# First sweep over the adjacency: mixing direct fp32 products with hi/lo split products, reordering each row's tiles, and moving all remainders to the Vector engine

A Trainium2 kernel in raw Bass, reviewed for correctness before it was run.

## The reference

~~~python
import numpy as np
import jax
import jax.numpy as jnp
def _softmax(x, axis=-1):
    return jax.nn.softmax(x, axis=axis)
def _gelu(x):
    return jax.nn.gelu(x, approximate=True)
def _silu(x):
    return jax.nn.silu(x)
def _sigmoid(x):
    return jax.nn.sigmoid(x)
def _layernorm(x, axis=-1, eps=1e-05):
    m = jnp.mean(x, axis=axis, keepdims=True)
    v = jnp.var(x, axis=axis, keepdims=True)
    return (x - m) / jnp.sqrt(v + eps)
def _scatter_add(tgt, idx, src, axis=0):
    return tgt.at[idx].add(src)
def _segment_sum(src, seg, n):
    return jax.ops.segment_sum(src, seg, n)
kernel_name = 'mk_adj_resnorm_d4_adj_r2_9172c1'
def setup_inputs(seed: int=0):
    np.random.seed(seed)
    _w = jnp.asarray
    def _rec_inputs():
        import jax
        import jax.numpy as jnp
        _gk = jax.random.key(seed)
        x = -0.000929 + 1 * jax.random.normal(jax.random.fold_in(_gk, 1), (4096, 128), jnp.float32)
        _w = (1.0 + jnp.arange(4096, dtype=jnp.float32)) ** (-0.5)
        _w = _w / _w.mean()
        _pij = jnp.clip(0.00390625 * _w[:, None] * _w[None, :], 0.0, 1.0)
        _a = jax.random.uniform(jax.random.fold_in(_gk, 2), (4096, 4096)) < _pij
        _a = jnp.logical_or(_a, jnp.eye(4096, dtype=bool))
        _af = _a.astype(jnp.float32)
        _af = _af * jax.random.uniform(jax.random.fold_in(_gk, 3), (4096, 4096), jnp.float32, 0.05, 1)
        adj = _af
        return (x, adj)
    x, adj = _rec_inputs()
    def _L0_gnn_setup():
        import jax, jax.numpy as jnp
        import numpy as np
        N = 4096
        F_IN = 128
        F_OUT = 128
        key = jax.random.key(seed)
        k1, k2, k3, k4, k5 = jax.random.split(key, 5)
        x = jax.random.normal(k1, (N, F_IN), dtype=jnp.float32)
        adj = jax.random.uniform(k2, (N, N), dtype=jnp.float32)
        kernel = jax.random.normal(k3, (F_IN, F_OUT), dtype=jnp.float32) * 0.05
        bias = jax.random.normal(k4, (F_OUT,), dtype=jnp.float32) * 0.05
        beta = jax.random.uniform(k5, (N,), dtype=jnp.float32)
        return {'x': x, 'adj': adj, 'kernel': kernel, 'bias': bias, 'beta': beta}
    _L0_gnn_all = _L0_gnn_setup()
    _L0_gnn_in = {k: v for k, v in _L0_gnn_all.items() if k in ('kernel', 'bias', 'beta')}
    del _L0_gnn_all
    def _L1_gnn_setup():
        import jax, jax.numpy as jnp
        import numpy as np
        N, D_IN, F1, F2, D_OUT = (5000, 128, 20, 20, 128)
        def _gcn(h, adj, W, b):
            return adj @ (h @ W) + b
        key = jax.random.key(seed)
        ks = jax.random.split(key, 8)
        x = jax.random.normal(ks[0], (N, D_IN), dtype=jnp.float32)
        adj = jax.random.uniform(ks[1], (N, N), dtype=jnp.float32)
        def glorot(k, fi, fo):
            s = 1.0 / np.sqrt(fi)
            return jax.random.uniform(k, (fi, fo), dtype=jnp.float32, minval=-s, maxval=s)
        W1 = glorot(ks[2], D_IN, F1)
        b1 = jnp.zeros((F1,), jnp.float32)
        W2 = glorot(ks[3], F1, F2)
        b2 = jnp.zeros((F2,), jnp.float32)
        W3 = glorot(ks[4], F2, D_OUT)
        b3 = jnp.zeros((D_OUT,), jnp.float32)
        return {'x': x, 'adj': adj, 'W1': W1, 'b1': b1, 'W2': W2, 'b2': b2, 'W3': W3, 'b3': b3}
    _L1_gnn_all = _L1_gnn_setup()
    _L1_gnn_in = {k: v for k, v in _L1_gnn_all.items() if k in ('W1', 'b1', 'W2', 'b2', 'W3', 'b3')}
    del _L1_gnn_all
    def _L2_gnn_setup():
        import jax, jax.numpy as jnp
        import numpy as np
        OVERFLOW_MARGIN = 1e-08
        N, D, OUT = (4096, 128, 128)
        key = jax.random.key(seed)
        k1, k2, k3 = jax.random.split(key, 3)
        values = jax.random.normal(k1, (N, D), dtype=jnp.float32)
        adjacency = jax.random.uniform(k2, (N, N), dtype=jnp.float32)
        W = jax.random.normal(k3, (D, OUT), dtype=jnp.float32) * 0.05
        b = jnp.zeros((OUT,), dtype=jnp.float32)
        return {'values': values, 'adjacency': adjacency, 'W': W, 'b': b}
    _L2_gnn_all = _L2_gnn_setup()
    _L2_gnn_in = {k: v for k, v in _L2_gnn_all.items() if k in ('W', 'b')}
    del _L2_gnn_all
    def _L3_gnn_setup():
        import jax, jax.numpy as jnp
        import numpy as np
        N = 4096
        D = 128
        def _xavier(key, shape):
            fan_in, fan_out = shape
            limit = float(np.sqrt(6.0 / (fan_in + fan_out)))
            return jax.random.uniform(key, shape, jnp.float32, -limit, limit)
        key = jax.random.key(seed)
        kH, kA, k1, k2, k3, k4 = jax.random.split(key, 6)
        return {'H': jax.random.normal(kH, (N, D), jnp.float32), 'adj': jax.random.uniform(kA, (N, N), jnp.float32), 'W_l': _xavier(k1, (D, D)), 'W_r': _xavier(k2, (D, D)), 'W_h': _xavier(k3, (D, D)), 'W_g': _xavier(k4, (D, D)), 'gamma': jnp.zeros((1,), jnp.float32)}
    _L3_gnn_all = _L3_gnn_setup()
    _L3_gnn_in = {k: v for k, v in _L3_gnn_all.items() if k in ('W_l', 'W_r', 'W_h', 'W_g', 'gamma')}
    del _L3_gnn_all
    return {'x': x, 'adj': adj, 'L0_gnn_kernel': _L0_gnn_in['kernel'], 'L0_gnn_bias': _L0_gnn_in['bias'], 'L0_gnn_beta': _L0_gnn_in['beta'], 'L1_gnn_W1': _L1_gnn_in['W1'], 'L1_gnn_b1': _L1_gnn_in['b1'], 'L1_gnn_W2': _L1_gnn_in['W2'], 'L1_gnn_b2': _L1_gnn_in['b2'], 'L1_gnn_W3': _L1_gnn_in['W3'], 'L1_gnn_b3': _L1_gnn_in['b3'], 'L2_gnn_W': _L2_gnn_in['W'], 'L2_gnn_b': _L2_gnn_in['b'], 'L3_gnn_W_l': _L3_gnn_in['W_l'], 'L3_gnn_W_r': _L3_gnn_in['W_r'], 'L3_gnn_W_h': _L3_gnn_in['W_h'], 'L3_gnn_W_g': _L3_gnn_in['W_g'], 'L3_gnn_gamma': _L3_gnn_in['gamma']}
def reference(x, adj, L0_gnn_kernel, L0_gnn_bias, L0_gnn_beta, L1_gnn_W1, L1_gnn_b1, L1_gnn_W2, L1_gnn_b2, L1_gnn_W3, L1_gnn_b3, L2_gnn_W, L2_gnn_b, L3_gnn_W_l, L3_gnn_W_r, L3_gnn_W_h, L3_gnn_W_g, L3_gnn_gamma):
    import jax
    import jax.numpy as jnp
    def _L0_gnn_ref(x, adj, kernel, bias, beta):
        import jax, jax.numpy as jnp
        import numpy as np
        N = 4096
        F_IN = 128
        F_OUT = 128
        inv_deg = 1.0 / (jnp.sum(adj, axis=1) + beta)
        agg = adj @ x + beta[:, None] * x
        out = inv_deg[:, None] * agg @ kernel + bias
        return out
    def _L1_gnn_ref(x, adj, W1, b1, W2, b2, W3, b3):
        import jax, jax.numpy as jnp
        import numpy as np
        N, D_IN, F1, F2, D_OUT = (5000, 128, 20, 20, 128)
        def _gcn(h, adj, W, b):
            return adj @ (h @ W) + b
        h = jax.nn.relu(_gcn(x, adj, W1, b1))
        h = jax.nn.relu(_gcn(h, adj, W2, b2))
        h = jax.nn.relu(_gcn(h, adj, W3, b3))
        return jax.nn.relu(h + x)
    def _L2_gnn_ref(values, adjacency, W, b):
        import jax, jax.numpy as jnp
        import numpy as np
        OVERFLOW_MARGIN = 1e-08
        N, D, OUT = (4096, 128, 128)
        fc_sc = values @ W + b
        d = jnp.sum(adjacency, axis=1)
        d_inv_sqrt = 1.0 / (jnp.sqrt(d) + OVERFLOW_MARGIN)
        laplacian = adjacency * d_inv_sqrt[:, None] * d_inv_sqrt[None, :]
        return laplacian @ fc_sc
    def _L3_gnn_ref(H, adj, W_l, W_r, W_h, W_g, gamma):
        import jax, jax.numpy as jnp
        import numpy as np
        N = 4096
        D = 128
        def _xavier(key, shape):
            fan_in, fan_out = shape
            limit = float(np.sqrt(6.0 / (fan_in + fan_out)))
            return jax.random.uniform(key, shape, jnp.float32, -limit, limit)
        H_l = H @ W_l
        H_r = H @ W_r
        S = H_l @ H_r.T
        beta = jax.nn.softmax(S, axis=-1)
        B = beta @ H
        O = B @ W_h @ W_g
        return adj @ H + gamma * O
    x = _layernorm(x + _L0_gnn_ref(x, adj, L0_gnn_kernel, L0_gnn_bias, L0_gnn_beta), axis=-1)
    x = _layernorm(x + _L1_gnn_ref(x, adj, L1_gnn_W1, L1_gnn_b1, L1_gnn_W2, L1_gnn_b2, L1_gnn_W3, L1_gnn_b3), axis=-1)
    x = _layernorm(x + _L2_gnn_ref(x, adj, L2_gnn_W, L2_gnn_b), axis=-1)
    x = _layernorm(x + _L3_gnn_ref(x, adj, L3_gnn_W_l, L3_gnn_W_r, L3_gnn_W_h, L3_gnn_W_g, L3_gnn_gamma), axis=-1)
    return x
_drawn_inputs = setup_inputs
def setup_inputs(seed=0):
    import zlib
    import numpy as np
    out = dict(_drawn_inputs(seed))
    spreads = {'L1_gnn_b1': (0.0, 0.1),
     'L1_gnn_b2': (0.0, 0.8),
     'L1_gnn_b3': (0.0, 0.8),
     'L2_gnn_b': (0.0, 0.1)}
    factors = {'L0_gnn_beta': 8.0}
    for name, (base, spread) in spreads.items():
        noise = np.random.default_rng([zlib.crc32(name.encode()), seed]).standard_normal(out[name].shape)
        drawn = base * np.exp(spread * noise) if base else spread * noise
        out[name] = jnp.asarray(drawn.astype(out[name].dtype))
    for name, factor in factors.items():
        out[name] = (out[name] * factor).astype(out[name].dtype)
    return out
~~~

## The kernel before

This version passed the check below.

Parts that the change does not touch are left out, as marked.

~~~python
from contextlib import ExitStack
import numpy as np
from collections import namedtuple
import concourse.bass as bass
from concourse import mybir
F32 = mybir.dt.float32
F32R = mybir.dt.float32r
ALU = mybir.AluOpType
ACT = mybir.ActivationFunctionType
AX_X = mybir.AxisListType.X
P = 128
N = 4096
D = 128
H = 20
HA = H + 1
NB = N // P
CB = 4
CW = CB * P
NC = NB // CB
GB = 2
NG = NB // GB
TW = GB * CW
NSWEEP = 6
NARROW = (1, 2, 3)
FLAT = (0, 1, 2, 3)
S4, S5 = 4, 5
RAW = 8
HL = 4
XP = 4
EPS = 1e-5
SQRT_GUARD = 1e-8
GQ = N // CW
KP = NB // 2
PW = 2 * CW
NT = GQ * KP
SUB_AT = 18
EXP_AT = 19
LAG = 21
RING = 22
SPLIT = tuple(range(1, KP, 2))
NSPLIT = len(SPLIT)
STAGES = {
# ... lines 43 to 50 left out
ORDER = (tuple(range(NC)), tuple(reversed(range(NC))), tuple(range(NC)), tuple(reversed(range(NC))))
AHEAD = (1, 2, 2)
LATE = (0, 1, 2, 3)
FILL = {4: (4, 5), 5: (5,)}
KEPT = tuple((c, c + 1) if c + 1 < NC else (c, c - 1) for c in range(NC))
Item = namedtuple("Item", "d h kept fused seq")
def row(s, r):
    return ORDER[s][r] if s in FLAT else r
def joined(s, c, d):
    return s < len(AHEAD) and used(s, c, d) and ORDER[s].index(c) - ORDER[s].index(d) >= AHEAD[s]
def used(s, c, d):
    return s == 0 or not joined(s - 1, c, d)
def held(s, c, d):
    return d in KEPT[c] and not (s == 0 and c in LATE)
def order_of(s, c):
    mine = [d for d in range(NC) if used(s, c, d) and not (s == 1 and d in FILL.get(c, ()))]
    if s == 0:
        last = [d for d in mine if c > 0 and d in KEPT[c] and d != c - 1] + [d for d in mine if d == c - 1]
    else:
        last = [d for d in (c + 1, c - 1, c) if d in mine and d in KEPT[c]]
        if s == 1:
            mine.reverse()
    mine = [d for d in mine if d not in last] + last
    newest = ORDER[s - 1][-1] if s > 0 else None
    if s > 0 and c in ORDER[s][:2]:
        mine = [d for d in mine if d != newest] + [d for d in mine if d == newest]
    if s in (1, 2) and c == ORDER[s][2]:
        mine = {1: [6, 7], 2: [1, 0, 3, 2]}[s]
    return mine
def plan():
    items, seq = {}, 0
    for s in FLAT:
        for r, c in enumerate(ORDER[s]):
            here = []
            for d in order_of(s, c):
                for h in range(CB // GB):
                    streamed = not held(s, c, d)
                    here.append(Item(d, h, not streamed, joined(s, c, d), seq if streamed else None))
                    seq += streamed
            items[s, r] = here
    return items, seq
ITEMS, T_WIDE = plan()
PLAIN = [[n for n, i in enumerate(ITEMS[0, c]) if not i.fused] for c in range(NC)]
POOL_LO = ((1, 2, 4, 6, 7, 9, 11, 12, 14), (0, 2, 3, 5, 7, 8, 10, 12, 13, 15), (0, 2, 4, 6, 8, 10, 11, 13, 15),
           (0, 2, 4, 6, 8, 10, 12, 14), (0, 2, 4, 6, 8, 10, 12, 14), (0, 3, 6, 9, 12, 15), (1, 5, 9, 13), (1, 5, 9, 13))
def first_counts():
    split, joint, at = {}, {}, 0
    for c in range(NC):
        for n, i in enumerate(ITEMS[0, c]):
            at += 1
            split[c, n] = at
            if i.fused and i.h == 1:
                at += 1
                joint[c, n - 1] = joint[c, n] = at
    return split, joint, at
SPLIT_AT, JOINT_AT, BASE_0 = first_counts()
T_FIRST = sum(not i.kept for c in range(NC) for i in ITEMS[0, c])
def sums_through(c, n):
    return sum(len(PLAIN[q]) - 1 for q in range(c)) + max(PLAIN[c].index(n), 1)
def lo_through(c, n):
    by_pool = n in POOL_LO[c]
    return by_pool, sum((m in POOL_LO[q]) == by_pool for q in range(c + 1) for m in range(NG) if (q, m) <= (c, n))
DVE_LO = sum(m not in POOL_LO[c] for c in range(NC) for m in range(NG))
STORES = [(s, r) for s in FLAT for r in range(NC) if any(i.fused for i in ITEMS[s, r])]
def row_end(s, r):
    return [(q, t) for q, t in sorted(ITEMS) if q == 0 or ITEMS[q, t][-1].kept].index((s, r)) + 1
def stored(s, c):
    return STORES.index((s, ORDER[s].index(c))) + 1 if (s, ORDER[s].index(c)) in STORES else 0
def same_bank(s, r):
    return max((n + 1 for n, (q, t) in enumerate(STORES) if (q, t) < (s, r) and t % 2 == r % 2), default=0)
def build(nc, adj_s, x_dram, beta_in, ident_in, comb_in, w, out):
    with ExitStack() as ctx:
        def sb(name, shape, dt=F32, on=ctx):
            return on.enter_context(nc.sbuf_tensor(name, shape, dt))
        def bank(name):
            return ctx.enter_context(nc.psum_tensor(name, [P, CW], F32))
# ... lines 127 to 216 left out
        acc01 = ctx.enter_context(nc.psum_tensor("acc01", [P, PW], F32))
        acc = [acc01[:, 0:CW], acc01[:, CW:PW]]
        rs01 = ctx.enter_context(nc.psum_tensor("rs01", [P, PW], F32))
        e0, e1 = bank("e0"), bank("e1")
        e23 = ctx.enter_context(nc.psum_tensor("e23", [P, PW], F32))
        e2, e3 = e23[:, 0:CW], e23[:, CW:PW]
        ahead = [rs01[:, 0:CW], rs01[:, CW:PW]]
        free_banks = (e0, e1)
        def sem(name):
            return ctx.enter_context(nc.semaphore(name))
        past_wait = sem("past_wait")
        first_in = sem("first_in")
        const_in, memset_done, out_done = sem("const_in"), sem("memset_done"), sem("out_done")
        x_in = [sem(f"x_in{i}") for i in range(XP)]
        raw_in = [sem(f"raw_in{i}") for i in range(RAW)]
        res_in = sem("res_in")
        x_hi_done, x_lo_done = sem("x_hi_done"), sem("x_lo_done")
        lo_pool_done = sem("lo_pool_done")
        sums_done = sem("sums_done")
        fill_mm, fill_done = sem("fill_mm"), sem("fill_done")
        hi_done, lo_done, pe_tile, pe_acc, sum_done = sem("hi_done"), sem("lo_done"), sem("pe_tile"), sem("pe_acc"), sem("sum_done")
        st_hi_done, st_lo_done = sem("st_hi_done"), sem("st_lo_done")
        st5_hi_done, st5_lo_done = sem("st5_hi_done"), sem("st5_lo_done")
        late_in = [sem(f"late_in{c}") for c in LATE]
        S = {k: sem(f"s_{k}") for k in STAGES}
        (wt_mm, wt_done, wt_mean, wt_scaled, wt_centred, qk_mm, qk_done, q_mm, q_hi_done,
         q_lo_done, k_hi_done, k_lo_done, v1_done, vh_done, vl_done, s_mm, s_copied, s_maxed,
         folded, mt_mm, m4_done, diag_done, row_mm, subbed, exped, ph_done, pl_done, pv_mm,
         bt_done, out_mm, lrec_done, lg_done, o1_done, o2_done, sa_done, ga_done, mva_done, fin_ve,
         fin_std, fin_rc, fin_nmr, fin_x, fin_xa, fin_xp, l_mm) = (sem(n) for n in (
# ... lines 247 to 257 left out
        def over_blocks(ap, n=CB):
            return ap.unsqueeze(1).broadcast_to([P, n, D])
        def chunks(eng, step):
            for s in range(NSWEEP):
                if s in FLAT:
# ... lines 263 to 267 left out
                with eng.Fori(0, (NC - 2) // 2) as i:
                    step(s, i * 2 + 2, 0)
                    step(s, i * 2 + 3, 1)
        def first(c):
            return isinstance(c, int) and c == 0
        def before(s, c):
            return (s - 1, NC - 1) if first(c) else (s, c - 1)
        def wide_no(s, c, g):
            return c * NG + ((s - S4) * NC * NG + g)
        def tile_no(s, c, g):
            return BASE_0 - T_FIRST + T_WIDE + wide_no(s, c, g)
        def hi_no(s, c, g):
            return NC * NG + wide_no(s, c, g)
        def lo_no(s, c, g):
            return DVE_LO + wide_no(s, c, g)
        def ring_through(seq):
            return BASE_0 - T_FIRST + seq + 1
        def group_no(s, c, g):
            return NG - 1 - g if s == S4 and first(c) else g
        def slot_no(s, c, g):
            return (T_WIDE + g) % RAW
        def landed(s, c, g):
            return c * (16 * NG // RAW) + 16 * ((T_WIDE + (s - S4) * NC * NG + g) // RAW + 1)
        def wait_slot(sp, s, c, g):
            if s == S4 and first(c) and g < RAW:
                sp.wait_ge(pe_tile, ring_through(T_WIDE - RAW + g))
            else:
                sp.wait_ge(lo_done, lo_no(s, c, g) - (RAW - 1))
        def wait_ring(sp, seq):
            t = seq - RAW
            if t < 0:
                return
            for c in range(NC):
                for n, i in enumerate(ITEMS[0, c]):
                    if i.seq == t:
                        wait_lo(sp, c, n)
                        if i.fused:
                            sp.wait_ge(pe_tile, JOINT_AT[c, n])
                        else:
                            sp.wait_ge(sum_done, sums_through(c, n))
                        return
            sp.wait_ge(pe_tile, ring_through(t))
        def wait_lo(eng, c, n):
            by_pool, count = lo_through(c, n)
            eng.wait_ge(lo_pool_done if by_pool else lo_done, count)
        def wait_row(eng, s, r):
            if s > 0 and not ITEMS[s, r][-1].kept:
                eng.wait_ge(pe_tile, ring_through(ITEMS[s, r][-1].seq))
            else:
                eng.wait_ge(pe_acc, row_end(s, r))
        def kept_tile(c, d, h):
            n = 2 * KEPT[c].index(d) + h
            region, base = {7: (kept_v, 0), 6: (kept_s, 0), 5: (kept_l, 0), 4: (kept_t, 0), 3: (kept_t, 4),
                            2: (kept_e, 0), 1: (kept_late, 0), 0: (kept_x, 0)}[c]
            return region[:, base + n, :]
        def tile_of(s, r, i):
            return kept_tile(row(s, r), i.d, i.h) if i.kept else raw[:, i.seq % RAW, :]
        def wait_tile(eng, s, r, i):
            c = row(s, r)
            if not i.kept:
                eng.wait_ge(raw_in[i.seq % RAW], 16 * (i.seq // RAW + 1))
            elif s == 0:
                eng.wait_ge(res_in, 64 * (c - len(LATE) + 1))
            elif s == 1 and c in LATE:
                eng.wait_ge(late_in[c], 64)
        def group(t, g):
            return t[:, g * GB * D:(g + 1) * GB * D]
# ... lines 335 to 354 left out
        TURNED = {r: [q for q in range(NC) if (q + 1 if q > 3 else q + 2) == r] for r in range(NC)}
        S4_PREPARED = {0: 2, 1: 1, 14: 0}
        LN_PARTS = ((0, 16), (16, 24), (24, NB))
        LN_SCALES = (NT - 34, NT - 4)
        POOL_LN = {NT - 53: (0, 3), NT - 51: (3, 6), NT - 49: (6, 9), NT - 47: (9, 12), NT - 45: (12, 14), NT - 43: (14, 16),
                   NT - 15: (16, 18), NT - 13: (18, 20), NT - 11: (20, 22), NT - 9: (22, 24)}
        LN_LAST = (NB - 2 * CB, NB - 3, NB)
        RESULT = ((0, 9, "fin_xp", 1), (9, 16, "fin_xp", 2), (16, 24, "fin_xp", 3), LN_LAST[:2] + ("fin_x", 1),
# ... lines 363 to 384 left out
        def h_blocks(s, c):
            if s == 2:
                return blocks(cols(h_b, c, CB * H))
            return blocks(cols(h_a, c, CB * HA))[:, :, 0:H]
        def alone(eng):
            eng.sem_inc(past_wait, 1)
        def wait_h(eng, s, d):
            eng.wait_ge(S["uw"], done("uw", s, ORDER[s].index(d)))
        block = ctx.enter_context(nc.Block())
        @block.sync
        def _(sp):
            def tile(c, g):
                return rows(adj_s, c * NG + g)
            def rows(t, n):
                return t[n] if isinstance(n, int) else t[bass.ds(n, 1)].rearrange("a p n -> (a p) n")
            def load_kept(c):
                if c > len(LATE):
                    sp.wait_ge(res_in, 64 * (c - len(LATE)))
                for d in KEPT[c]:
                    for h in range(2):
                        sp.dma_start(kept_tile(c, d, h), tile(c, 2 * d + h)).then_inc(res_in, 16)
            def load_late():
                sp.wait_ge(pe_acc, NC)
                for c in reversed(LATE):
                    for d in KEPT[c]:
                        for h in range(2):
                            sp.dma_start(kept_tile(c, d, h), tile(c, 2 * d + h)).then_inc(late_in[c], 16)
            def flat(s, r):
                c = row(s, r)
                if s == 0 and c not in LATE:
                    load_kept(c)
                for n, i in enumerate(ITEMS[s, r]):
                    g = 2 * i.d + i.h
                    if s == 0 and c == 0 and n % (NG // XP) == 0:
                        part_no = g * XP // NG
                        sp.dma_start(cols(x, part_no, NB * D // XP),
                                     cols(x_dram, part_no, NB * D // XP)).then_inc(x_in[part_no], 16)
                    if i.kept:
                        continue
                    if i.seq == first_of_1 + RAW:
                        load_late()
                    wait_ring(sp, i.seq)
                    sp.dma_start(raw[:, i.seq % RAW, :], tile(c, g)).then_inc(raw_in[i.seq % RAW], 16)
            first_of_1 = min(i.seq for r in range(NC) for i in ITEMS[1, r] if not i.kept)
            def step(s, c, par):
# ... lines 430 to 432 left out
                for g in range(NG):
                    wait_slot(sp, s, c, g)
                    k = slot_no(s, c, g)
                    sp.dma_start(raw[:, k, :], tile(c, group_no(s, c, g))).then_inc(raw_in[k], 16)
            chunks(sp, step)
            for a, b, by, count in RESULT:
                sp.wait_ge({"fin_x": fin_x, "fin_xa": fin_xa, "fin_xp": fin_xp}[by], count)
                sp.dma_start(out[:, a * D:b * D], v[:, a * D:b * D]).then_inc(out_done, 16)
            sp.wait_ge(out_done, 16 * len(RESULT))
        @block.gpsimd
        def _(pool):
            pool.wait_ge(first_in, 16 * len(consts_first))
            pool.wait_ge(x_in[0], 16)
            def keep_old_x(s, c):
                if s == 5:
                    if first(c):
                        pool.wait_ge(S["resid"], done("resid", 4, NC - 1))
                    else:
                        pool.wait_ge(S["xfin"], done("xfin", 5, c) - 1)
                        pool.wait_ge(S["mm1"], done("mm1", 5, c) - 1)
                    pool.wait_ge(S["xw"], done("xw", 4, NC - 1))
                else:
                    if not (s == 0 and first(c)):
                        pool.wait_ge(S["resid"], done("resid", s, c) - 1)
                        pool.wait_ge(S["xw"], done("xw", s, c) - 1)
                alone(pool)
                if s == 0 and first(c):
                    pool.wait_ge(const_in, n_const)
                if s == 0:
                    nc.gpsimd.tensor_tensor(blocks(xb[:, :]), blocks(cols(x, c)), over_blocks(bias0[:, :]),
                                            ALU.add).then_inc(S["xb"], 1)
                else:
                    nc.gpsimd.tensor_copy(xb[:, :], cols(x, row(s, c))).then_inc(S["xb"], 1)
            def stationary5_lo(d):
                pool.wait_ge(st5_hi_done, d + 1)
                nc.gpsimd.tensor_tensor(cols(st5_lo, d), cols(x, d), cols(st5_hi, d).bitcast(F32),
                                        ALU.subtract).then_inc(st5_lo_done, 1)
            def remainder(c, n):
                u = c * NG + n
                pool.wait_ge(hi_done, u + 1)
                nc.gpsimd.tensor_tensor(t_lo[:, u % HL, :], tile_of(0, c, ITEMS[0, c][n]),
                                        t0_hi[:, u % HL, :].bitcast(F32), ALU.subtract).then_inc(lo_pool_done, 1)
            def first_row(c):
                for n in range(NG):
                    if n == 1 and c > 0:
                        if c == 1:
                            for part in range(1, XP):
                                pool.wait_ge(x_in[part], 16)
                        keep_old_x(0, c - 1)
                    if n == 5:
                        if c > 0:
                            pool.wait_ge(pe_acc, c)
                            alone(pool)
                        nc.gpsimd.tensor_tensor(blocks(bx[:, :]), blocks(cols(x, c)), spread(cols(beta, c, CB)),
                                                ALU.mult).then_inc(S["bx"], 1)
                    if n == 13 and c > 0:
                        pool.wait_ge(S["norm"], done("norm", 0, c - 1))
                        alone(pool)
                        nc.gpsimd.tensor_copy(cols(x, c - 1), xn[:, :]).then_inc(S["xw"], 1)
                    if n in POOL_LO[c]:
                        remainder(c, n)
            def step(s, c, par):
                if s == 0:
                    first_row(c)
                    return
                ps, pc = before(s, c)
                if s == S4 and not (isinstance(c, int) and c < 2):
                    stationary5_lo(c - 2)
                if s == S5 and first(c):
                    stationary5_lo(NC - 2)
                if ps in STAGES["xb"]:
                    keep_old_x(ps, pc)
                if ps in STAGES["xw"]:
                    pool.wait_ge(S["norm"], done("norm", ps, pc))
                    alone(pool)
                    nc.gpsimd.tensor_copy(cols(x, row(ps, pc)), xn[:, :]).then_inc(S["xw"], 1)
                if s == S5 and first(c):
                    stationary5_lo(NC - 1)
            chunks(pool, step)
            keep_old_x(5, NC - 1)
            def keys_lo(c):
                pool.wait_ge(k_hi_done, c + 1)
                nc.gpsimd.tensor_tensor(cols(k_lo, c - 1), cols(v, c), cols(k_hi, c - 1).bitcast(F32),
                                        ALU.subtract).then_inc(k_lo_done, 1)
            def add_one(j):
                part = cols(x, j, 2 * CW)
# ... lines 519 to 521 left out
            def normalise_first(a, b):
                pool.wait_ge(fin_nmr, 1 if b <= LN_PARTS[0][1] else 2)
                for n in range(a, b):
                    i = nc.gpsimd.tensor_scalar(block_of(v, n), block_of(xf, n), rstd_a[:, n:n + 1],
# ... lines 526 to 528 left out
            def weights_lo(n):
                m = split_no(n)
                pool.wait_ge(ph_done, m + 1)
                nc.gpsimd.tensor_tensor(ring_lo[:, n % RING, :], slot(n), p_hi[:, m % 2, :].bitcast(F32),
                                        ALU.subtract).then_inc(pl_done, 1)
            pool.wait_ge(pe_tile, tile_no(S5, NC - 1, NG - 1) + 1)
            pool.wait_ge(S["xb"], done("xb", 5, NC - 1))
            for c in range(1, NC):
                keys_lo(c)
# ... lines 538 to 545 left out
        def _(act):
            def stationary_hi(d):
                act.wait_ge(S["vw"], done("vw", 3, ORDER[3].index(d)))
                nc.scalar.activation(cols(st_hi, d), cols(v, d), ACT.Copy).then_inc(st_hi_done, 1)
            def stationary5_hi(d):
                act.wait_ge(S["xw"], done("xw", 4, d))
                nc.scalar.activation(cols(st5_hi, d), cols(x, d), ACT.Copy).then_inc(st5_hi_done, 1)
            def evacuate(s, c, par):
                if s in NARROW:
# ... lines 555 to 557 left out
                else:
                    act.wait_ge(pe_tile, tile_no(s, c, NG - 1) + 1)
                if not (s == 0 and first(c)):
                    act.wait_ge(S["mm1"], done("mm1", s, c) - 1)
                nc.scalar.activation(at[:, :], acc[par][:, :], ACT.Copy).then_inc(S["at"], 1)
            def store_ahead(s, r):
                if (s, r) not in STORES:
                    return
                wait_row(act, s, r)
                if s > 0:
                    act.wait_ge(S["at"], done("at", s, r))
                nc.scalar.activation(sums[:, row(s, r), :], ahead[r % 2], ACT.Copy).then_inc(sums_done, 1)
            def second(s, c):
                if s == 0:
# ... lines 572 to 577 left out
                elif s == 5:
                    act.wait_ge(S["mm1"], done("mm1", s, c))
                    nc.scalar.activation(cols(v, c), e2[:, :], ACT.Copy).then_inc(S["ht"], 1)
            def deviation(s, c):
                if s in STAGES["std"]:
# ... lines 583 to 593 left out
            def transposed(s, c):
                if s in STAGES["xt"]:
                    act.wait_ge(S["tx"], done("tx", s, c))
                    if not (s == 0 and first(c)):
                        act.wait_ge(S["mu"], done("mu", s, c) - 1)
                    nc.scalar.activation(xt[:, :], e2[:, :], ACT.Copy).then_inc(S["xt"], 1)
            def next_h(s, c):
                if s in STAGES["uw"]:
                    if s == 0:
                        act.wait_ge(S["mu"], done("mu", s, c))
                    else:
                        act.wait_ge(S["mm2"], done("mm2", s, c))
                    nc.scalar.activation(h_blocks(s + 1, row(s, c)), blocks(e3[:, 0:CB * H]),
                                         ACT.Copy).then_inc(S["uw"], 1)
            def operand_hi(part):
                act.wait_ge(x_in[part], 16)
                nc.scalar.activation(cols(x_hi, part, NB * D // XP), cols(x, part, NB * D // XP),
                                     ACT.Copy).then_inc(x_hi_done, 1)
            def first_row(c):
                for n, i in enumerate(ITEMS[0, c]):
                    u = c * NG + n
                    if c == 0 and n % (NG // XP) == 0:
                        operand_hi(n * XP // NG)
                    wait_tile(act, 0, c, i)
                    if u >= HL:
                        act.wait_ge(pe_tile, SPLIT_AT[divmod(u - HL, NG)])
                    nc.scalar.activation(t0_hi[:, u % HL, :], tile_of(0, c, i), ACT.Copy).then_inc(hi_done, 1)
                    if c == 0:
                        if n == 4:
                            for dst, src in consts:
                                nc.scalar.dma_start(dst[:, :], src).then_inc(const_in, 16)
                        continue
                    if n == 2:
                        evacuate(0, c - 1, 1 - c % 2)
                        store_ahead(0, c - 1)
                    if n == 4:
                        second(0, c - 1)
                    if n == 8:
                        deviation(0, c - 1)
# ... lines 633 to 662 left out
            def step(s, c, par):
# ... lines 664 to 670 left out
                for g in range(NG):
# ... lines 672 to 679 left out
                    if not (s == S4 and first(c) and g < HL):
                        act.wait_ge(pe_tile, tile_no(s, c, g) - (HL - 1))
                    nc.scalar.activation(t_hi[:, g % HL, :], raw[:, k, :], ACT.Copy).then_inc(hi_done, 1)
                    if g == 2:
                        evacuate(ps, pc, 1 - par)
# ... lines 685 to 692 left out
                if s == 5 and first(c):
                    act.wait_ge(wt_mm, 1)
                    nc.scalar.activation(w_t[:, 0:3 * D], e1[:, 0:3 * D], ACT.Copy).then_inc(wt_done, 1)
                if s == 5 and isinstance(c, int) and c == 1:
                    act.wait_ge(qk_mm, 1)
                    nc.scalar.activation(w_qk[:, :], e1[:, 0:D], ACT.Copy)
                    nc.scalar.activation(w_hg[:, :], e1[:, D:2 * D], ACT.Copy).then_inc(qk_done, 1)
                    nc.scalar.activation(k0_hi[:, :], cols(v, 0), ACT.Copy).then_inc(k_hi_done, 1)
                    query_hi(0)
            def query_hi(i):
                act.wait_ge(q_mm, i + 1)
                nc.scalar.activation(q_hi[:, i % 2, :], query_bank(i)[:, :], ACT.Copy).then_inc(q_hi_done, 1)
            for dst, src in consts_first:
                nc.scalar.dma_start(dst[:, :], src).then_inc(first_in, 16)
            chunks(act, step)
            evacuate(5, NC - 1, 1)
            def keys_hi(c):
                if c == NC - 1:
                    act.wait_ge(S["ht"], done("ht", 5, c))
                nc.scalar.activation(cols(k_hi, c - 1), cols(v, c), ACT.Copy).then_inc(k_hi_done, 1)
            def values_hi(j):
                k = SPLIT[j]
                act.wait_ge(v1_done, 2 * k * D // (2 * CW) + 1)
                nc.scalar.activation(v_hi[:, j, :], x[:, 2 * k * D:2 * (k + 1) * D], ACT.Copy).then_inc(vh_done, 1)
            def exponent(n):
                act.wait_ge(subbed, n + 1)
                nc.scalar.activation(slot(n), slot(n), ACT.Exp).then_inc(exped, 1)
                if n % KP in SPLIT:
                    m = split_no(n)
                    act.wait_ge(exped, n + 1)
                    if m > 1:
                        act.wait_ge(pv_mm, split_pair(m - 2) + 1)
                    nc.scalar.activation(p_hi[:, m % 2, :], slot(n), ACT.Copy).then_inc(ph_done, 1)
            def copy_scores(t):
                act.wait_ge(s_mm, t + 1)
                if t >= RING:
                    act.wait_ge(pv_mm, t - RING + 1)
                nc.scalar.activation(slot(t), score_bank(t)[:, :], ACT.Copy).then_inc(s_copied, 1)
            def evacuate_weighted(i):
                act.wait_ge(pv_mm, (i + 1) * KP)
                if i > 0:
                    act.wait_ge(out_mm, i)
                nc.scalar.activation(bt[:, :], acc[i % 2][:, :], ACT.Copy).then_inc(bt_done, 1)
            def last_deviation(part):
                a, b = LN_PARTS[part]
# ... lines 738 to 766 left out
        def _(dve):
# ... lines 768 to 771 left out
            def row_sum(c, k):
# ... lines 773 to 775 left out
                if k == 1:
                    wait_tile(dve, 0, c, mine)
                    if c > 0:
                        dve.wait_ge(S["rr"], done("rr", 0, c) - 1)
                    nc.vector.tensor_tensor(rsum[:, :], tile_of(0, c, mine), tile_of(0, c, other),
                                            ALU.add).then_inc(sum_done, 1)
                    return
                dve.wait_ge(sum_done, sums_through(c, n) - 1)
                nc.vector.tensor_tensor(rsum[:, :], rsum[:, :], tile_of(0, c, other), ALU.add).then_inc(sum_done, 1)
            def fold(c):
                dve.wait_ge(sum_done, sums_through(c, PLAIN[c][-1]))
                if c > 0:
                    dve.wait_ge(S["mm1"], done("mm1", 0, c) - 1)
                nc.vector.tensor_tensor(row_folded, rsum[:, 0:CW], rsum[:, CW:2 * CW],
                                        ALU.add).then_inc(S["rr"], 1)
            def operand_lo(part):
                dve.wait_ge(x_hi_done, part + 1)
                nc.vector.tensor_tensor(cols(x_lo, part, NB * D // XP), cols(x, part, NB * D // XP),
                                        cols(x_hi, part, NB * D // XP).bitcast(F32), ALU.subtract).then_inc(x_lo_done, 1)
            def remainder(c, n):
                u = c * NG + n
                dve.wait_ge(hi_done, u + 1)
                nc.vector.tensor_tensor(t_lo[:, u % HL, :], tile_of(0, c, ITEMS[0, c][n]),
                                        t0_hi[:, u % HL, :].bitcast(F32), ALU.subtract).then_inc(lo_done, 1)
            def first_row(c):
                for n in range(NG):
                    if c == 0 and n % (NG // XP) == 0:
                        operand_lo(n * XP // NG)
                    if n not in POOL_LO[c]:
                        remainder(c, n)
                    if n in PLAIN[c][1:]:
                        row_sum(c, PLAIN[c].index(n))
                    if n == PLAIN[c][-1]:
                        fold(c)
                    if c > 0:
                        if n == 4:
                            residual_1(0, c - 1)
                        if n == 5:
                            residual_2(0, c - 1)
                        if n == 6:
                            statistics(0, c - 1)
                        if n == 8:
                            scales(0, c - 1)
            def stationary_lo(d):
                dve.wait_ge(st_hi_done, ORDER[3].index(d) + 1)
                nc.vector.tensor_tensor(cols(st_lo, d), cols(v, d), cols(st_hi, d).bitcast(F32),
                                        ALU.subtract).then_inc(st_lo_done, 1)
            def evacuate_narrow(s, r):
                if s not in NARROW:
# ... lines 825 to 828 left out
                if stored(s - 1, c) or s == 1 and c in FILL:
                    if s == 1 and c in FILL:
                        dve.wait_ge(fill_done, len(FILL))
                    else:
                        dve.wait_ge(sums_done, stored(s - 1, c))
# ... lines 834 to 929 left out
            def step(s, c, par):
# ... lines 931 to 938 left out
                for g in range(NG):
                    if s == S4 and first(c) and g in S4_PREPARED:
                        if S4_PREPARED[g] == 0:
                            laplacian_h(NC - 1)
                        stationary_lo(S4_PREPARED[g])
                    dve.wait_ge(hi_done, hi_no(s, c, g) + 1)
                    k = g % HL
                    nc.vector.tensor_tensor(t_lo[:, k, :], raw[:, slot_no(s, c, g), :],
# ... lines 947 to 1084 left out
        def _(pe):
# ... lines 1086 to 1167 left out
                    pe.wait_ge(S["xfin"], done("xfin", 5, NC - 1))
                if i > 2:
                    pe.wait_ge(o1_done, i - 2)
                mm(query_bank(i)[:, :], w_qk[:, :], cols(v, i), start=True, stop=True).then_inc(q_mm, 1)
            def first_sweep(c, par):
                a, f = acc[par], ahead[par]
                items = ITEMS[0, c]
                joint = [i.d for i in items if i.fused]
                if c > 1:
                    pe.wait_ge(S["at"], done("at", 0, c) - 2)
                for n, i in enumerate(items):
                    if c == 0:
                        pe.wait_ge(x_lo_done, i.d * XP // NC + 1)
                    hi, lo = t0_hi[:, n % HL, :], t_lo[:, n % HL, :]
                    pe.wait_ge(hi_done, c * NG + n + 1)
                    for j in range(GB):
                        b, m = i.d * CB + i.h * GB + j, slice(j * CW, (j + 1) * CW)
                        mm(a[:, :], block_of(x_hi, b), hi[:, m], start=(n == 0 and j == 0), stop=False)
                        mm(a[:, :], block_of(x_lo, b), hi[:, m], start=False, stop=False)
                    wait_lo(pe, c, n)
                    for j in range(GB):
                        b, m = i.d * CB + i.h * GB + j, slice(j * CW, (j + 1) * CW)
                        k = mm(a[:, :], block_of(x_hi, b), lo[:, m], start=False, stop=False)
                    k.then_inc(pe_tile, 1)
                    if i.fused and i.h == 1:
                        wait_h(pe, 0, i.d)
                        if i.d == joint[0] and same_bank(0, c):
                            pe.wait_ge(sums_done, same_bank(0, c))
                        for b in range(CB):
                            t = tile_of(0, c, items[n - 1 + b // GB])
                            k = mm(f[32 * b:32 * b + HA, :], cols(h_a, i.d * CB + b, HA),
                                   t[:, b % GB * CW:(b % GB + 1) * CW], start=(i.d == joint[0]),
                                   stop=(i.d == joint[-1]))
                        k.then_inc(pe_tile, 1)
                    if c > 0:
                        if n == 1:
# ... lines 1204 to 1208 left out
                if c == 0:
                    pe.wait_ge(first_in, 16 * len(consts_first))
                pe.wait_ge(S["bx"], done("bx", 0, c))
                for n in range(CB):
# ... lines 1213 to 1228 left out
            def opening(s):
# ... lines 1230 to 1232 left out
                if s == 1:
# ... lines 1234 to 1240 left out
                    epilogue_4(ps, pr)
                    pe.wait_ge(fill_done, len(FILL))
                else:
                    pe.wait_ge(S["at"], done("at", s, 0) - 2)
# ... lines 1245 to 1255 left out
            def products(s, r, n):
# ... lines 1257 to 1276 left out
                if not i.kept:
                    m.then_inc(pe_tile, 1)
                elif n == len(items) - 1:
                    m.then_inc(pe_acc, 1)
# ... lines 1281 to 1310 left out
            def wide_sweep(s, c, par):
# ... lines 1312 to 1316 left out
                for g in range(NG):
                    k, gg = g % HL, group_no(s, c, g)
                    hi, lo = t_hi[:, k, :], t_lo[:, k, :]
                    if first(c) and g % 2 == 0:
                        if s == S4:
                            pe.wait_ge(st_lo_done, ORDER[3].index(gg // 2) + 1)
                        else:
                            pe.wait_ge(st5_lo_done, gg // 2 + 1)
                    pe.wait_ge(hi_done, hi_no(s, c, g) + 1)
                    for j in range(GB):
                        b, m = gg * GB + j, slice(j * CW, (j + 1) * CW)
# ... lines 1328 to 1435 left out
INPUTS = ["beta", "L0_gnn_kernel", "L0_gnn_bias", "L1_gnn_W1", "L1_gnn_b1", "L1_gnn_W2", "L1_gnn_b2", "L1_gnn_b3",
          "L2_gnn_W", "L2_gnn_b", "L3_gnn_W_l", "L3_gnn_W_r", "L3_gnn_W_h", "L3_gnn_W_g",
          "L3_gnn_gamma"]
def kernel(**inputs):
# ... lines 1440 to 1456 left out
    aps = {k: nc.dram_tensor(f"in_{k}", a.shape, F32, kind="ExternalInput").ap() for k, a in arrays.items()}
    out = nc.dram_tensor("out", (P, NB * D), F32, kind="ExternalOutput").ap()
# ... lines 1459 to 1462 left out
~~~

## The change

The first sweep used to split every adjacency tile into a rounded part and a remainder, with three products per block. This version splits only the tiles shared with the next layer plus a few chosen plain ones, and multiplies the other plain tiles directly as fp32 `x` times fp32 tile. Each row now interleaves its joint and plain tiles so that splitting work is spread evenly. GpSimd no longer computes remainders, so one `lo_done` count, numbered by `SPLIT_LIST`, serves all split tiles.

~~~diff
--- before.py
+++ after.py
@@ -63,10 +63,17 @@
 def held(s, c, d):
     return d in KEPT[c] and not (s == 0 and c in LATE)
 def order_of(s, c):
     mine = [d for d in range(NC) if used(s, c, d) and not (s == 1 and d in FILL.get(c, ()))]
+    if s == 0 and c == 0:
+        return mine
     if s == 0:
-        last = [d for d in mine if c > 0 and d in KEPT[c] and d != c - 1] + [d for d in mine if d == c - 1]
+        joint, plain = list(range(c)), [d for d in mine if d > c + 1] + [d for d in (c, c + 1) if d < NC]
+        mine = []
+        while joint or plain:
+            due = len(mine) * c >= (c - len(joint) + 1) * NC - NC // 2
+            mine.append(joint.pop(0) if joint and (due or not plain) else plain.pop(0))
+        last = [c - 1]
     else:
         last = [d for d in (c + 1, c - 1, c) if d in mine and d in KEPT[c]]
         if s == 1:
             mine.reverse()
@@ -90,10 +97,14 @@
             items[s, r] = here
     return items, seq
 ITEMS, T_WIDE = plan()
 PLAIN = [[n for n, i in enumerate(ITEMS[0, c]) if not i.fused] for c in range(NC)]
-POOL_LO = ((1, 2, 4, 6, 7, 9, 11, 12, 14), (0, 2, 3, 5, 7, 8, 10, 12, 13, 15), (0, 2, 4, 6, 8, 10, 11, 13, 15),
-           (0, 2, 4, 6, 8, 10, 12, 14), (0, 2, 4, 6, 8, 10, 12, 14), (0, 3, 6, 9, 12, 15), (1, 5, 9, 13), (1, 5, 9, 13))
+PLAIN_SPLIT = (0, 4, 5, 5, 5, 5, 4, 2)
+def split_tiles(c):
+    n, k = len(PLAIN[c]), PLAIN_SPLIT[c]
+    return [m for m in range(NG) if m not in PLAIN[c]] + [PLAIN[c][(2 * j + 1) * n // (2 * k)] for j in range(k)]
+SPLIT_0 = [sorted(split_tiles(c)) for c in range(NC)]
+SPLIT_LIST = [(c, n) for c in range(NC) for n in SPLIT_0[c]]
 def first_counts():
     split, joint, at = {}, {}, 0
     for c in range(NC):
         for n, i in enumerate(ITEMS[0, c]):
@@ -106,12 +117,10 @@
 SPLIT_AT, JOINT_AT, BASE_0 = first_counts()
 T_FIRST = sum(not i.kept for c in range(NC) for i in ITEMS[0, c])
 def sums_through(c, n):
     return sum(len(PLAIN[q]) - 1 for q in range(c)) + max(PLAIN[c].index(n), 1)
-def lo_through(c, n):
-    by_pool = n in POOL_LO[c]
-    return by_pool, sum((m in POOL_LO[q]) == by_pool for q in range(c + 1) for m in range(NG) if (q, m) <= (c, n))
-DVE_LO = sum(m not in POOL_LO[c] for c in range(NC) for m in range(NG))
+def split_no_0(c, n):
+    return SPLIT_LIST.index((c, n))
 STORES = [(s, r) for s in FLAT for r in range(NC) if any(i.fused for i in ITEMS[s, r])]
 def row_end(s, r):
     return [(q, t) for q, t in sorted(ITEMS) if q == 0 or ITEMS[q, t][-1].kept].index((s, r)) + 1
 def stored(s, c):
@@ -230,9 +239,8 @@
         x_in = [sem(f"x_in{i}") for i in range(XP)]
         raw_in = [sem(f"raw_in{i}") for i in range(RAW)]
         res_in = sem("res_in")
         x_hi_done, x_lo_done = sem("x_hi_done"), sem("x_lo_done")
-        lo_pool_done = sem("lo_pool_done")
         sums_done = sem("sums_done")
         fill_mm, fill_done = sem("fill_mm"), sem("fill_done")
         hi_done, lo_done, pe_tile, pe_acc, sum_done = sem("hi_done"), sem("lo_done"), sem("pe_tile"), sem("pe_acc"), sem("sum_done")
         st_hi_done, st_lo_done = sem("st_hi_done"), sem("st_lo_done")
@@ -276,11 +284,11 @@
             return c * NG + ((s - S4) * NC * NG + g)
         def tile_no(s, c, g):
             return BASE_0 - T_FIRST + T_WIDE + wide_no(s, c, g)
         def hi_no(s, c, g):
-            return NC * NG + wide_no(s, c, g)
+            return len(SPLIT_LIST) + wide_no(s, c, g)
         def lo_no(s, c, g):
-            return DVE_LO + wide_no(s, c, g)
+            return len(SPLIT_LIST) + wide_no(s, c, g)
         def ring_through(seq):
             return BASE_0 - T_FIRST + seq + 1
         def group_no(s, c, g):
             return NG - 1 - g if s == S4 and first(c) else g
@@ -299,18 +307,18 @@
                 return
             for c in range(NC):
                 for n, i in enumerate(ITEMS[0, c]):
                     if i.seq == t:
-                        wait_lo(sp, c, n)
                         if i.fused:
                             sp.wait_ge(pe_tile, JOINT_AT[c, n])
+                            return
+                        if (c, n) in SPLIT_LIST:
+                            sp.wait_ge(lo_done, split_no_0(c, n) + 1)
                         else:
-                            sp.wait_ge(sum_done, sums_through(c, n))
+                            sp.wait_ge(pe_tile, SPLIT_AT[c, n])
+                        sp.wait_ge(sum_done, sums_through(c, n))
                         return
             sp.wait_ge(pe_tile, ring_through(t))
-        def wait_lo(eng, c, n):
-            by_pool, count = lo_through(c, n)
-            eng.wait_ge(lo_pool_done if by_pool else lo_done, count)
         def wait_row(eng, s, r):
             if s > 0 and not ITEMS[s, r][-1].kept:
                 eng.wait_ge(pe_tile, ring_through(ITEMS[s, r][-1].seq))
             else:
@@ -466,13 +474,8 @@
             def stationary5_lo(d):
                 pool.wait_ge(st5_hi_done, d + 1)
                 nc.gpsimd.tensor_tensor(cols(st5_lo, d), cols(x, d), cols(st5_hi, d).bitcast(F32),
                                         ALU.subtract).then_inc(st5_lo_done, 1)
-            def remainder(c, n):
-                u = c * NG + n
-                pool.wait_ge(hi_done, u + 1)
-                nc.gpsimd.tensor_tensor(t_lo[:, u % HL, :], tile_of(0, c, ITEMS[0, c][n]),
-                                        t0_hi[:, u % HL, :].bitcast(F32), ALU.subtract).then_inc(lo_pool_done, 1)
             def first_row(c):
                 for n in range(NG):
                     if n == 1 and c > 0:
                         if c == 1:
@@ -488,10 +491,8 @@
                     if n == 13 and c > 0:
                         pool.wait_ge(S["norm"], done("norm", 0, c - 1))
                         alone(pool)
                         nc.gpsimd.tensor_copy(cols(x, c - 1), xn[:, :]).then_inc(S["xw"], 1)
-                    if n in POOL_LO[c]:
-                        remainder(c, n)
             def step(s, c, par):
                 if s == 0:
                     first_row(c)
                     return
@@ -610,15 +611,16 @@
                 nc.scalar.activation(cols(x_hi, part, NB * D // XP), cols(x, part, NB * D // XP),
                                      ACT.Copy).then_inc(x_hi_done, 1)
             def first_row(c):
                 for n, i in enumerate(ITEMS[0, c]):
-                    u = c * NG + n
                     if c == 0 and n % (NG // XP) == 0:
                         operand_hi(n * XP // NG)
-                    wait_tile(act, 0, c, i)
-                    if u >= HL:
-                        act.wait_ge(pe_tile, SPLIT_AT[divmod(u - HL, NG)])
-                    nc.scalar.activation(t0_hi[:, u % HL, :], tile_of(0, c, i), ACT.Copy).then_inc(hi_done, 1)
+                    if n in SPLIT_0[c]:
+                        u = split_no_0(c, n)
+                        wait_tile(act, 0, c, i)
+                        if u >= HL:
+                            act.wait_ge(pe_tile, SPLIT_AT[SPLIT_LIST[u - HL]])
+                        nc.scalar.activation(t0_hi[:, u % HL, :], tile_of(0, c, i), ACT.Copy).then_inc(hi_done, 1)
                     if c == 0:
                         if n == 4:
                             for dst, src in consts:
                                 nc.scalar.dma_start(dst[:, :], src).then_inc(const_in, 16)
@@ -792,17 +794,17 @@
                 dve.wait_ge(x_hi_done, part + 1)
                 nc.vector.tensor_tensor(cols(x_lo, part, NB * D // XP), cols(x, part, NB * D // XP),
                                         cols(x_hi, part, NB * D // XP).bitcast(F32), ALU.subtract).then_inc(x_lo_done, 1)
             def remainder(c, n):
-                u = c * NG + n
+                u = split_no_0(c, n)
                 dve.wait_ge(hi_done, u + 1)
                 nc.vector.tensor_tensor(t_lo[:, u % HL, :], tile_of(0, c, ITEMS[0, c][n]),
                                         t0_hi[:, u % HL, :].bitcast(F32), ALU.subtract).then_inc(lo_done, 1)
             def first_row(c):
                 for n in range(NG):
                     if c == 0 and n % (NG // XP) == 0:
                         operand_lo(n * XP // NG)
-                    if n not in POOL_LO[c]:
+                    if n in SPLIT_0[c]:
                         remainder(c, n)
                     if n in PLAIN[c][1:]:
                         row_sum(c, PLAIN[c].index(n))
                     if n == PLAIN[c][-1]:
@@ -1176,19 +1178,27 @@
                 if c > 1:
                     pe.wait_ge(S["at"], done("at", 0, c) - 2)
                 for n, i in enumerate(items):
                     if c == 0:
-                        pe.wait_ge(x_lo_done, i.d * XP // NC + 1)
-                    hi, lo = t0_hi[:, n % HL, :], t_lo[:, n % HL, :]
-                    pe.wait_ge(hi_done, c * NG + n + 1)
-                    for j in range(GB):
-                        b, m = i.d * CB + i.h * GB + j, slice(j * CW, (j + 1) * CW)
-                        mm(a[:, :], block_of(x_hi, b), hi[:, m], start=(n == 0 and j == 0), stop=False)
-                        mm(a[:, :], block_of(x_lo, b), hi[:, m], start=False, stop=False)
-                    wait_lo(pe, c, n)
-                    for j in range(GB):
-                        b, m = i.d * CB + i.h * GB + j, slice(j * CW, (j + 1) * CW)
-                        k = mm(a[:, :], block_of(x_hi, b), lo[:, m], start=False, stop=False)
+                        pe.wait_ge(x_in[i.d * XP // NC], 16)
+                    blocks_of = [(i.d * CB + i.h * GB + j, slice(j * CW, (j + 1) * CW)) for j in range(GB)]
+                    if n in SPLIT_0[c]:
+                        u = split_no_0(c, n)
+                        hi, lo = t0_hi[:, u % HL, :], t_lo[:, u % HL, :]
+                        if u == 0:
+                            pe.wait_ge(x_lo_done, XP)
+                        pe.wait_ge(hi_done, u + 1)
+                        for b, m in blocks_of:
+                            mm(a[:, :], block_of(x_hi, b), hi[:, m], start=(n == 0 and m.start == 0), stop=False)
+                            mm(a[:, :], block_of(x_lo, b), hi[:, m], start=False, stop=False)
+                        pe.wait_ge(lo_done, u + 1)
+                        for b, m in blocks_of:
+                            k = mm(a[:, :], block_of(x_hi, b), lo[:, m], start=False, stop=False)
+                    else:
+                        wait_tile(pe, 0, c, i)
+                        for b, m in blocks_of:
+                            k = mm(a[:, :], block_of(x, b), tile_of(0, c, i)[:, m],
+                                   start=(n == 0 and m.start == 0), stop=False)
                     k.then_inc(pe_tile, 1)
                     if i.fused and i.h == 1:
                         wait_h(pe, 0, i.d)
                         if i.d == joint[0] and same_bank(0, c):
~~~

## The check

The check is the build for the chip, then a run in the instruction-level simulator with its race detector on. The run must end, and the outputs must be finite and agree with the reference within bounds. The ways it can end:

A. it passes
B. a data race: two accesses to the same memory (SBUF, PSUM or DRAM) that nothing orders, a PSUM bank conflict among them
C. a semaphore race: a wait that different increments can meet, or an increment or clear that is not ordered with a wait and can change what the wait sees
D. deadlock or hang: instructions wait on each other for ever, whether the build finds the cycle, the simulator stops, or the run times out
E. NaN or inf turns up in an output or on the way
F. wrong values: finite, but they differ from the reference by more than the check allows
G. a read of memory that was never written or still holds another tile's data, or an access out of bounds
H. the build refuses the kernel: no space, an operand or instruction that the hardware rules do not allow, or a check of the builder such as low-precision accumulation
I. the chip stops the program with an error

## The review, before the run

**Direct reads of `x` against its in-place update.** Pool overwrites `cols(x, c - 1)` during row c, so a direct product must never use a chunk d < c.
- Chunks d < c are joint at sweep 0, because `AHEAD[0]` is 1. `split_tiles` puts every non-plain tile in the split set, so these use the old `x_hi` and `x_lo`.
- Direct tiles therefore have d >= c. Reads of chunk c-1 end by row c-1, and Pool writes only after `pe_acc` and `norm` for that row.
- In row 0 PE waits `x_in[i.d * XP // NC]`, which is part d//2 and correct. The first split tile is in row 1 and waits `x_lo_done` at 4, which also covers `x_hi`.

**Orders.** Working the loop through by hand:
- Row 1 is 3,4,5,6,7,1,2,0.
- Row 4 is 6,0,7,1,4,2,5,3.
- Row 5 is 7,0,5,1,2,6,3,4.
- Row 6 is 6,0,1,7,2,3,4,5.
- Row 7 is 7,0,...,6.

Each chunk appears once and c-1 is last, so `wait_h` for the newest h stays at n = 15. Both halves of a chunk stay adjacent, as `JOINT_AT` and `items[n - 1 + b // GB]` need.

**Counts.** PE increments `pe_tile` once per item in either branch and once per joint pair, as `first_counts` does. The streamed totals are unchanged, so later `ring_through` values hold. `hi_done` and `lo_done` both total `len(SPLIT_LIST)`, and `hi_no` and `lo_no` start there. The split indices are distinct because k <= n in every row.

**Raw ring.**
- Fused: `JOINT_AT` alone suffices, because PE waited `lo_done` first and that follows the ACT and DVE reads.
- Split plain: `lo_done` plus `sum_done` covers ACT and both DVE reads. PE does not read the raw tile.
- Direct: `SPLIT_AT` plus `sum_done` covers PE and DVE.
- PE waits the full 16 per transfer through `wait_tile`. For kept tiles it waits `64 * (c - 3)`, which only all four loads can meet.

**Split slots.** ACT reuses `t0_hi[u % HL]` after `SPLIT_AT[SPLIT_LIST[u - HL]]`. By then PE has read both `hi` and `lo` of that slot, and DVE's `t_lo` write follows through `hi_done`.

**PSUM.** `start=(n == 0 and m.start == 0)` fires once per row in either branch. A single first matmul opens the bank, as the Trainium skill's page "PSUM — Partial Sum Buffer" requires. `S["at"]` still guards bank reuse. Direct operands are both F32, as `tile_of` and `x` are used without a bitcast elsewhere, and N is 512. Accuracy should not get worse.

**Deadlock.** The ring allows positions up to about seven ahead of PE, and the split slots are looser than before, so the old epilogue positions still fit. Row 0 works: x part 3 is issued after `pe_tile` 4 and `sum_done` 3, both reachable.

**Least trusted place: `fold` in late rows.** The last plain index was 13 in rows 1 to 7. It is now 11 in row 5, 7 in row 6 and 1 in row 7.
- In row 7 DVE waits for `mm1` of row 6 at n = 1. PE runs its first epilogue block at `if n == 1`, needing `lo_done` of items 0 and 1. DVE issues both remainders before the fold.
- ACT supplies `at` at n = 2, and its slot wait is on (6,14), already done. So there is no cycle if `mm1` is in that block, which its place as the first step after `at` supports.
- `row_folded` is now live across `residual_1(0, 6)`. If it shares storage with a Vector scratch buffer, degrees of chunk 7 would be wrong. Its only guard is `mm1`, which suggests it has its own storage, though the allocation is not shown.

**Row sums.** `row_sum` explicitly waits for `mine`, so the unshown lines presumably wait for `other` through `wait_tile` rather than the renumbered `hi_done`.

Chances: A 0.79, B 0.04, C 0.02, D 0.06, E 0.01, F 0.05, G 0.01, H 0.02, I 0.00.
Forecast: A

## The result

The version passed the check. It also gave the right result on a Trainium2 chip.

## An earlier try

An earlier version of this change deadlocked:

~~~text
DeadlockException: Deadlock detected!
simulate(): machine quiescent with 17 timeline(s) still parked — deadlock:
  core 0 I-1475: parked on SemWait { wait: SyncWait { sync_type: semaphore, id: 105, ant_name: Some("x_in0"), wait_mode: sem_ge_imm, wait_value: Some(16), wait_reg: None }, receive_overhead_ns: 35 }
  core 0 I-1478: parked on DeviceAcquire { device: Engine { engine: Pool, component: WAIT_STAGE }, role: OTHER, parts: DeviceParts { mask: 65535, mode: 0 } }
  core 0 I-1927: parked on SemWait { wait: SyncWait { sync_type: semaphore, id: 105, ant_name: Some("x_in0"), wait_mode: sem_ge_imm, wait_value: Some(16), wait_reg: None }, receive_overhead_ns: 8 }
  core 0 I-1929: parked on DeviceAcquire { device: Engine { engine: Activation, component: WAIT_STAGE }, role: OTHER, parts: DeviceParts { mask: 65535, mode: 0 } }
  core 0 I-1930: parked on DeviceAcquire { device: Engine { engine: Activation, component: WAIT_STAGE }, role: OTHER, parts: DeviceParts { mask: 65535, mode: 0 } }
  core 0 I-4163: parked on SemWait { wait: SyncWait { sync_type: semaphore, id: 118, ant_name: Some("x_hi_done"), wait_mode: sem_ge_imm, wait_value: Some(1), wait_reg: None }, receive_overhead_ns: 7 }
[cut]
~~~

From that version to this one:

~~~diff
--- before.py
+++ after.py
@@ -58,25 +58,27 @@
     return ORDER[s][r] if s in FLAT else r
 def joined(s, c, d):
     return s < len(AHEAD) and used(s, c, d) and ORDER[s].index(c) - ORDER[s].index(d) >= AHEAD[s]
 def used(s, c, d):
     return s == 0 or not joined(s - 1, c, d)
 def held(s, c, d):
     return d in KEPT[c] and not (s == 0 and c in LATE)
 def order_of(s, c):
     mine = [d for d in range(NC) if used(s, c, d) and not (s == 1 and d in FILL.get(c, ()))]
+    if s == 0 and c == 0:
+        return mine
     if s == 0:
         joint, plain = list(range(c)), [d for d in mine if d > c + 1] + [d for d in (c, c + 1) if d < NC]
         mine = []
         while joint or plain:
-            ahead = len(mine) * c >= (c - len(joint) + 1) * NC - NC // 2
-            mine.append(joint.pop(0) if joint and (ahead or not plain) else plain.pop(0))
-        last = [d for d in mine if d == c - 1]
+            due = len(mine) * c >= (c - len(joint) + 1) * NC - NC // 2
+            mine.append(joint.pop(0) if joint and (due or not plain) else plain.pop(0))
+        last = [c - 1]
     else:
         last = [d for d in (c + 1, c - 1, c) if d in mine and d in KEPT[c]]
         if s == 1:
             mine.reverse()
     mine = [d for d in mine if d not in last] + last
     newest = ORDER[s - 1][-1] if s > 0 else None
     if s > 0 and c in ORDER[s][:2]:
         mine = [d for d in mine if d != newest] + [d for d in mine if d == newest]
     if s in (1, 2) and c == ORDER[s][2]:
~~~

## Which parts matter

Each of these was run through the same check:

- the change without its part at lines 614 to 796 (from `u = c * NG + n`) of the kernel before: failed with a data race ("RaceCondition: Single-core race (core 0) / WRITE(raw) without proper synchronization with prior op READ(raw) which is Activation instruction #4, but this WRITE is only synchronized with Activation instructions through #3. The current op is SDMA packets on HWDGE queue of SP (qSPDynamicHW) engines 0,1,2,3,4,5,6,7,8,9,10,11,12,13,14,15 (#11 on engine 0). / Prior Instruction I-1929 : ACT Activation wait:S[raw_in0]>=16 out=[dt.float32r@t0_hi_set:[[4096, 128], [1, 1024]]] in=[dt.float32@raw_set:[[8192, 128], [1, 1024]], 0, 1, 0] func=ActivationFunctionType.Cop")

## Why

Two runs decide two of the risky places. The rest rests on the code.

**Row 0's order and the loads of `x`.** Sync issues a part of `x` at n = 0, 4, 8, 12, and picks the part from the tile: `part_no = g * XP // NG`. ACT and DVE pick theirs from n: `operand_hi(n * XP // NG)` and `operand_lo(n * XP // NG)`. The two agree when row 0 runs its chunks as 0 to 7, which `if s == 0 and c == 0: return mine` ensures.

The earlier try lacked that guard, so row 0 ran 2, 3, 4, 5, 6, 7, 0, 1.
- Sync, the holder, issues parts 1, 2 and 3 at n = 0, 4 and 8. It reaches part 0 only at n = 12.
- Before that, at n = 8, `wait_ring` needs `pe_tile` 1 and `sum_done` 1.
- ACT waits at n = 0 for `x_in[0]`. DVE waits at n = 0 in `operand_lo(0)` for `x_hi_done`, so it never reaches its first row sum at n = 1.

Sync thus waits for DVE, DVE for ACT, and ACT for Sync. The tool text shows the waits on `x_in0` and on `x_hi_done` 1. Sync's own wait is not among the lines printed, so that link comes from the code.

**Raw ring slots of direct tiles.** For a direct tile `wait_ring` asks for `SPLIT_AT[c, n]` on `pe_tile`, then `sum_done`. That covers PE and the row sum, but not ACT. It is enough only because `if n in SPLIT_0[c]` keeps ACT away from direct tiles.

The run without the part at lines 614 to 796 let ACT convert every tile again. It also put back the old numbering in DVE's `remainder`, which row 0 never calls. The detector then found a WRITE(raw) unordered with an ACT read that waits `raw_in0` for 16. That value belongs to seq 0, row 0's first tile. The next load into that slot is seq 8.

**Split and joint tiles in the ring.** A split plain tile waits `lo_done`, which follows ACT's read through `hi_done`, and then `sum_done`. A joint tile waits `JOINT_AT`. PE reaches that count only after `pe.wait_ge(lo_done, u + 1)`, so both earlier readers are done. Dropping the `sum_done` wait would leave the row sum's read of the slot without cover, and dropping the `JOINT_AT` wait would do the same for the joint product's read (neither was run).

**Old or new `x`.** In row c, Pool overwrites chunk c - 1. Direct products read the live `x`, and `split_tiles` puts every non-plain tile in the split set, so direct tiles have d >= c. A joint tile taken directly could have read normalised values (not run).

**Counts.** The split list holds 56 joint tiles and 30 chosen plain ones, 86 in all, where it was 128. ACT and DVE each increment once per entry, and `hi_no` and `lo_no` start from `len(SPLIT_LIST)`. Leaving `NC * NG` in `hi_no` would ask for increments that never come in time (not run). `pe_tile` still rises once per item in both branches, so later `ring_through` values hold.

**What stays open.** No run isolates the PE branch, the new base counts or the earlier `fold` in rows 5 to 7. The storage of `row_folded` and the epilogue lines are left out, and only the pass as a whole speaks for them.

## On a chip

This version also gave the right result on a Trainium2 chip, so that question is closed for the run reported; no timing is shown. A Vector instruction that reads what the previous one wrote can read stale data on silicon when no semaphore orders the two, according to the Trainium skill's page "VectorE: DVE Perf Modes", and the running row sum has one in `dve.wait_ge(sum_done, sums_through(c, n) - 1)`.

## The review in hindsight

The forecast was right. The deciding step was to take the three kinds of tile separately and name the readers of each raw slot: "Direct: `SPLIT_AT` plus `sum_done` covers PE and DVE." The run without the part at lines 614 to 796 shows that this cover fails once ACT also reads a direct tile. The review stated the split rule for joint tiles, but it did not say outright that the direct cover depends on ACT skipping those tiles.

One real gap lies at row 0. The review lists the orders of rows 1 and 4 to 7, and then says "Row 0 works: x part 3 is issued after `pe_tile` 4 and `sum_done` 3, both reachable." The numbers are right: n = 12 follows `wait_ring` for seq 11, whose predecessor is seq 3. They were worked out for the order 0 to 7, and do not hold for the earlier try's order, where part 3 is issued at n = 8.

The review did not name the early `return mine` as the line that gives this order. Nor did it set Sync's choice of part, taken from the chunk, beside ACT's and DVE's, taken from n. That pairing is where the earlier try deadlocked.

The place given least trust, `fold` in the late rows, turned out harmless in this run.

## What to carry to other kernels

When the order of work is changed, look for places where one engine picks a transfer from the item and another picks it from the position: the two may agree under the old order and not under the new one, and a ring of limited slots can turn the mismatch into a deadlock. When a reader is taken away from some tiles and the slot's wait is loosened to match, list the remaining readers of each kind of tile. The two edits must stand together, because the loosened wait with the old reader left in was a data race here.
